# A change to a kernel

A Trainium2 kernel in raw Bass. Each change is traced through the code before it is run; then its result is given, and at the end why.

## The inputs

From the reference program:

~~~python
kernel_name = 'mk_xattn_ffn_d1_seqx_r4_b2c291'
~~~

The reference program's inputs, by name, type and shape:

~~~text
x: float32 [32, 128, 256]
ctx_1024: float32 [32, 128, 256]
itok_BxS_8_8191: int32 [32, 128]
itok_BxS2_1_8191: int32 [32, 128]
mask_BxSxS2_if1: int32 [32, 128, 128]
L0_xattn_W_q: float32 [256, 256]
L0_xattn_W_k: float32 [256, 256]
L0_xattn_W_v: float32 [256, 256]
L0_xattn_W_o: float32 [256, 256]
L0_ffn_W_exp: float32 [256, 1024]
L0_ffn_b_exp: float32 [1024]
L0_ffn_up_weights: float32 [10, 512, 2, 2]
L0_ffn_up_bias: float32 [1024]
L0_ffn_down_weights: float32 [10, 512, 2, 2]
L0_ffn_W_con: float32 [1024, 256]
L0_ffn_b_con: float32 [256]
L0_ffn_down_bias: float32 [256]
~~~

## The kernel

This version passes the check below. Parts that the changes do not touch are left out, as marked.

~~~python
from collections import namedtuple
from functools import partial
from contextlib import ExitStack
import concourse.bass as bass
from concourse import mybir
ALU = mybir.AluOpType
ACT = mybir.ActivationFunctionType
AX_X = mybir.AxisListType.X
F32 = mybir.dt.float32
F32R = mybir.dt.float32r
BF16 = mybir.dt.bfloat16
I32 = mybir.dt.int32
P = 128
BATCHES = 32
DM = 256
KD = DM // P
HEADS, HD = 16, 16
HID = 1024
HC = HID // P
GB = 4
G = BATCHES // GB
GT = GB * P
BLOCK_STAGES = 7
MIX_STAGES = 3
PARTS = 3
HH = 8
VW = 32
EPS = 1e-5
MASKED = -(2.0 ** 100)
SCORE_ROWS = 6 * HD + 2 * PARTS
SCORE_ROWS_M = SCORE_ROWS + PARTS
HID_BUFS = 4
LAG = 2
MIX_TMP = 2
STACK_DMAS = 8
FACTOR_AT = [HC * (2 ** (k + 1) - 2) for k in range(BLOCK_STAGES)]
FACTOR_N = HC * (2 ** (BLOCK_STAGES + 1) - 2)
MIX_UP = [(k, blk * 2 * s + sub, blk * 2 * s + sub + s, blk * s + sub)
          for k, s in enumerate((1, 2, 4)) for blk in range(HC // (2 * s)) for sub in range(s)]
MIX_DOWN = [x for k in (2, 1, 0) for x in MIX_UP if x[0] == k]
def build(nc, x, ctx_t, masks, pos, slopes, w_attn, w_exp_t, w_con, up_bias, out_bias,
          up_factors, down_factors, up_mix, down_mix, ones, out):
    part_scr = nc.dram_tensor("part_scr", (2, 2, PARTS, DM, GT), BF16).ap()
    pos_scr = nc.dram_tensor("pos_scr", (2, PARTS, P, GT), BF16).ap()
    max_scr = nc.dram_tensor("max_scr", (GB, PARTS * HEADS, P), BF16).ap()
    with ExitStack() as stack:
        def sb(name, shape, dt=F32):
            return stack.enter_context(nc.sbuf_tensor(name, shape, dt))
        def sem(name):
            return stack.enter_context(nc.semaphore(name))
        def region(name, *lives):
            tensors, size = [], 0
            for n, life in enumerate(lives):
                words = 0
                with ExitStack() as at_start:
                    for m, (shape, dt) in enumerate(life):
                        tensors.append(at_start.enter_context(nc.sbuf_tensor(f"{name}_{n}_{m}", [P, *shape], dt)))
# ... lines 58 to 95 left out
        values_1 = sb("values1", [P, GB, HEADS, VW])
        mix_tmp = sb("mix_tmp", [P, MIX_TMP, DM + 1])
        tokens = ((KD, GT), F32R)
        weight = ((KD, DM), F32R)
# ... lines 100 to 119 left out
        psum = stack.enter_context(nc.psum_tensor("psum", [P, 8, 512], F32))
        wa_in = [sem(f"wa_in{w}") for w in range(4)]
        pos_in = sem("pos_in")
        all_masks_in, squares_done, least_found, rows_found, masked_full, masked_ready = (
            sem(n) for n in ("all_masks_in", "squares_done", "least_found", "rows_found", "masked_full", "masked_ready"))
        small_in = sem("small_in")
        wc_in = sem("wc_in")
        wet_in = sem("wet_in")
        factors_in = sem("factors_in")
        waits_passed = sem("waits_passed")
        x_in = [sem(f"x_in{r}") for r in range(2)]
        ctx_in = sem("ctx_in")
        mask_in = sem("mask_in")
        ident_ready = sem("ident_ready")
        ones_ready = sem("ones_ready")
        ones_in = [sem(f"ones_in{r}") for r in range(2)]
        w_high = sem("w_high")
        w_split = sem("w_split")
        pos_val, pos_hi, pos_rest, pos_mid, pos_split = (sem(f"pos_{n}") for n in ("val", "hi", "rest", "mid", "split"))
        pos_stored = sem("pos_stored")
        grow = sem("grow")
        pre_full = sem("pre_full")
        pre_free = sem("pre_free")
        mix_first = sem("mix_first")
        mix_out = sem("mix_out")
        made_full = sem("made_full")
        made_high = sem("made_high")
        made_free = sem("made_free")
        bias_ready = sem("bias_ready")
        stats_done, var_done, eps_done, rstd_done, xn_done = (
            sem(f"{n}_done") for n in ("stats", "var", "eps", "rstd", "xn"))
        bank_full = [[sem(f"bank_full{s}{c}") for c in range(2)] for s in range(2)]
        bank_free = [[sem(f"bank_free{s}{c}") for c in range(2)] for s in range(2)]
        pair_full = [sem(f"pair_full{c}") for c in range(2)]
        pair_free = [sem(f"pair_free{c}") for c in range(2)]
        turn_full = sem("turn_full")
        turn_free = sem("turn_free")
        pv_full = sem("pv_full")
        pv_free = sem("pv_free")
        x_high, a_high, ctx_high = (
            sem(n) for n in ("x_high", "a_high", "ctx_high"))
        ctx_split = [sem(f"ctx_split{c}") for c in range(2)]
        part1_done, part2_done, parts_done = (
            sem(n) for n in ("part1_done", "part2_done", "parts_done"))
        parts_stored = [sem(f"{side}_parts_stored") for side in ("q", "k")]
# ... lines 165 to 183 left out
        FIRST_STEP, LOOP_STEP, LOOP_TURNS, LAST_STEP = -2, 1, 2, G
        BUTTERFLIES = {G - 2: "down mixes", G - 1: "up mixes", G: "products"}
        def stages(step):
            return [g if 0 <= g < G else None for g in (step, step - 1, step + 2, step + 1)]
        SCORE_T = [("exp", 1, 2 * GB), ("max", 0, 0), ("turn_x", 2, 1), ("query", 2, 1)]
        SCORE = [("max", 0, 2 * GB), ("value", 3, 1), ("output", 1, 1)]
        PAIR = [("key", 3, 1), ("attn", 1, 1)]
        def counts(uses):
            table, done = {}, 0
            for step in range(FIRST_STEP, LAST_STEP + 1):
                for name, stage, number in uses:
                    g = stages(step)[stage]
                    if g is not None:
                        table[name, g] = done
                        done += GB if (name, g) == ("max", 0) else number
            return table
        slot_table = [counts(SCORE_T), counts(SCORE)]
        pair_table = counts(PAIR)
        turn_table, turned = {}, 0
        for step in range(FIRST_STEP, LAST_STEP + 1):
            here = [(n, g) for n, g in zip(("rows", "heads"), stages(step)) if g is not None]
            for n, g in here:
                turn_table[n, g] = (turned + (len(here) == 2 and n == "rows"), len(here))
            turned += GB * len(here)
        def at(table, name, g):
            value = table[name, g.start]
            if isinstance(g.turn, int) and g.turn == 0 and isinstance(g.n, int):
                return value
            by = table[name, g.start + 2] - value
            return value + by * g.turn
        def turn_at(name, g, b):
            first, by = turn_table[name, g.start]
            if isinstance(g.n, int):
                return first + by * b
            return first + by * b + 2 * GB * 2 * g.turn
        def wait(eng, s, value):
            if not (isinstance(value, int) and value <= 0):
                eng.wait_ge(s, value)
        def wait_apart(eng, s, value):
            if isinstance(value, int):
                wait(eng, s, value)
            else:
                eng.wait_ge(s, value)
                eng.sem_inc(waits_passed, 1)
        def groups(first, turn=0):
            return [None if g is None else Group(g + 2 * turn, g, turn) for g in stages(first)]
        def opening(step):
            for j in range(FIRST_STEP, 0):
                step(None, *groups(j))
        def pipeline(eng, step, begin=0):
            for j in range(begin, LOOP_STEP):
                step(None, *groups(j))
            with eng.Fori(0, LOOP_TURNS) as turn:
                step(None, *groups(LOOP_STEP, turn))
                step(None, *groups(LOOP_STEP + 1, turn))
            for j in range(LOOP_STEP + 2 * LOOP_TURNS, LAST_STEP + 1):
                step(BUTTERFLIES.get(j), *groups(j))
        def norm_stats(g, batches):
            xg = x_all[:, bass.ds(GB * g, GB), :]
            for b in batches:
                last = nc.vector.bn_stats(stats[:, b, :], xg[:, b, :])
                if b == GB - 1:
                    last.then_inc(stats_done, 1)
        def norm_measure(dve, n):
            wait_apart(dve, stats_done, n + 1)
            for b in range(GB):
                last = nc.vector.bn_aggr(mean_var[:, b, :], stats[:, b, :])
            last.then_inc(var_done, 1)
        def norm_apply(dve, g, n, batches=range(GB)):
            xg = x_all[:, bass.ds(GB * g, GB), :]
            if batches[0] == 0:
                dve.wait_ge(rstd_done, n + 1)
            for b in batches:
                last = nc.vector.tensor_scalar(xn[:, b, :], xg[:, b, :], mean_var[:, b, 0:1], rstd[:, b:b + 1],
                                               ALU.subtract, ALU.mult)
                if b == GB - 1:
                    last.then_inc(xn_done, 1)
        def norm_rstd(pool, n):
            wait_apart(pool, var_done, n + 1)
            nc.gpsimd.tensor_scalar(var_eps[:, :], mean_var[:, :, 1], EPS, None, ALU.add).then_inc(eps_done, 1)
            wait_apart(pool, eps_done, n + 1)
            nc.gpsimd.tensor_tensor(rstd[:, :], var_eps[:, :], neg_half[:, :], ALU.pow).then_inc(rstd_done, 1)
        T = [psum[:, c, :] for c in range(2)]
        def turn_ffn_tokens(pe, g):
            pe.wait_ge(xn_done, g + 1 + G)
            for c in range(2):
                wait(pe, t_free[c], g)
                for b in range(GB):
                    last = nc.tensor.transpose(T[c][:, b * P:(b + 1) * P], xn[:, b, c * P:(c + 1) * P], ident[:, :])
                last.then_inc(t_full[c], 1)
        def take_ffn_tokens(act, g):
            for c in range(2):
                act.wait_ge(t_full[c], g + 1)
                nc.scalar.activation(xh[:, c, :], T[c], ACT.Copy).then_inc(t_high, 1)
        def split_ffn_tokens(dve, g):
            for c in range(2):
                dve.wait_ge(t_high, 2 * g + c + 1)
                nc.vector.tensor_tensor(xl[:, c, :], T[c], xh[:, c, :].bitcast(F32), ALU.subtract)\
                    .then_inc(t_free[c], 1)
        def mixes():
            for d, (bufs, plan) in ((1, ([mix_spare[:, :, 0:DM], down_a], MIX_DOWN)), (0, ([mix_spare, wet], MIX_UP))):
                for n, (k, a, b, pair) in enumerate(plan):
                    src, dst = bufs[n // 4 % 2], bufs[1 - n // 4 % 2]
                    w = mixw[d][:, k, pair, :]
                    wa0, wb0, wa1, wb1 = (0, 1, 2, 3) if d == 0 else (0, 2, 1, 3)
                    yield src, dst, a, b, a, w[:, wa0:wa0 + 1], w[:, wb0:wb0 + 1]
                    yield src, dst, a, b, b, w[:, wa1:wa1 + 1], w[:, wb1:wb1 + 1]
        PRODUCT_TURNS = (0, 1, 3, 4, 6)
        all_mixes = list(enumerate(mixes()))
        N_MIX = len(all_mixes) // 2
        STAGE_MIX = N_MIX // MIX_STAGES
        DOWN_MIX_TURNS = (0, 0, 0, 0, 4, 9, 14, 19, 24)
        def mix_turn(butterfly, i):
            if butterfly == "down mixes":
                return all_mixes[DOWN_MIX_TURNS[i]:DOWN_MIX_TURNS[i + 1]]
            if butterfly == "up mixes":
                return all_mixes[N_MIX + 3 * i:N_MIX + 3 * (i + 1)]
            return []
        def mix_source_ready(eng, n):
            if n == 0:
                eng.wait_ge(small_in, 48)
                eng.wait_ge(wc_in, 16)
                eng.wait_ge(parts_done, 4 * G)
            elif n == N_MIX:
                eng.wait_ge(pre_free, HC // 2)
            elif n % STAGE_MIX == 0:
                eng.wait_ge(mix_out, n)
        last_block = (BLOCK_STAGES - 1) % 2
        SLOT = [psum[:, 0:2, :], psum[:, 2:4, :]]
        PV, TURN = psum[:, 4, :], psum[:, 5, :]
        PAIR_BANK = [psum[:, 6, :], psum[:, 7, :]]
        HALF_TOKENS = [slice(0, GT // 2), slice(GT // 2, GT)]
        flat = "p a b -> p (a b)"
        made_pieces = [(w1h[:, k, :], w1l[:, k, :]) for k in range(KD)]
        made_pieces += [(blocks[1 - last_block].rearrange(flat), None)]
        made_pieces += [tuple(w[:, c:c + HC // 2, :].rearrange(flat) for w in (w2h, w2l)) for c in (0, HC // 2)]
        def use(s, name, g):
            return at(slot_table[s], name, g)
        def max_use(g, i):
            return (i % 2, use(i % 2, "max", g) + i // 2) if g.start == 0 else (1, use(1, "max", g) + i)
        def bank_is_full(eng, s, name, g, c):
            eng.wait_ge(bank_full[s][c], use(s, name, g) + 1)
        def round_of(g):
            return g.start // 2 + g.turn
        with nc.Block() as block:
            @block.sync
            def _(sp):
                def load_x(g, n_round):
                    sp.dma_start(x_all[:, bass.ds(GB * g, GB), :],
                                 x[bass.ds(GB * g, GB)].rearrange("b p n -> p b n")).then_inc(x_in[n_round], 16)
                def load_ctx(g):
                    sp.dma_start(ctx_raw[:], ctx_t[bass.ds(g, 1)].rearrange("g p k n -> p (g k) n"))\
                        .then_inc(ctx_in, 16)
                def store_parts(g, pieces):
                    for n in pieces:
                        wait_apart(sp, parts_done, 4 * g.n + n + 1)
                        side, m = n // 2, n % 2
                        sp.dma_start(part_scr[g.start % 2, side, :, m * P:(m + 1) * P, :].rearrange("a p n -> p a n"),
                                     parts[:, n]).then_inc(parts_stored[side], 16)
                def store_max(g, b):
                    wait_apart(sp, turn_free, turn_at("rows", g, b) + 1)
                    sp.dma_start(max_scr[b], max_rows[:, b, :]).then_inc(max_stored[b], 16)
                def load_max(g, b):
                    wait_apart(sp, max_stored[b], 16 * (g.n + 1))
                    sp.dma_start(q_stack[g.start % 2][SCORE_ROWS:SCORE_ROWS_M, :, b * P:(b + 1) * P],
                                 max_scr[b].rearrange("(a h) n -> a h n", a=PARTS)).then_inc(max_in[b], 16)
                def load_stacks(g, attend, half):
                    r = g.start % 2
                    if half == 0:
# ... lines 353 to 357 left out
                        for side in range(2):
                            wait_apart(sp, parts_stored[side], 32 * (g.n + 1))
                    if attend is not None:
                        wait_apart(sp, bank_full[0][1], use(0, "exp", attend) + GB * (half + 1))
                    tok = HALF_TOKENS[half]
                    for side, st, pieces in ((0, q_stack[r], [(0, 0, 3), (3, 0, 2), (5, 0, 1)]),
                                             (1, k_stack[r], [(0, 0, 3), (3, 1, 2), (5, 2, 1)])):
                        scr = part_scr[r, side].rearrange("a (i h) n -> (a i) h n", h=HEADS)
                        for row, part, n in pieces:
                            if side == 0 or n == 1:
                                src = scr[HD * part:HD * (part + n), :, tok]
                            else:
                                src = scr[None, HD * part:HD * (part + 1), :, tok].to_broadcast([n, HD, HEADS, GT // 2])
                            sp.dma_start(st[HD * row:HD * (row + n), :, tok], src).then_inc(stack_in[r][half], 16)
                        row = 6 * HD + (PARTS if side == 0 else 0)
                        sp.dma_start(st[row:row + PARTS, :, tok], pos_scr[side][:, bass.ds(HEADS * g.n, HEADS), tok])\
                            .then_inc(stack_in[r][half], 16)
                def step(butterfly, maxima, attend, project, value):
                    if attend:
                        store_max(attend, GB - 1)
                    def with_max(store=None, load=None):
                        if maxima and store is not None:
                            store_max(maxima, store)
                        if maxima and load is not None:
                            load_max(maxima, load)
                    if project and project.start + 1 < G:
                        load_x(project.n + 1, (project.start + 1) % 2)
                    if attend:
                        load_max(attend, GB - 1)
                    if value and value.start == G - 1:
                        sp.wait_ge(bank_full[0][1], use(0, "query", value) + 1)
                        sp.dma_start(mix_spare[:, :, 0:DM], w_con).then_inc(wc_in, 16)
                    if value:
                        store_parts(value, (2, 3))
                    if butterfly == "down mixes":
                        sp.wait_ge(parts_stored[1], 32 * G)
                        sp.dma_start(factors[:], up_factors).then_inc(factors_in, 16)
                        sp.dma_start(wet[:], w_exp_t).then_inc(wet_in, 16)
                    with_max(store=0)
                    if value:
                        load_stacks(value, attend, 0)
                    with_max(load=0)
                    with_max(store=1)
                    if value:
                        load_stacks(value, attend, 1)
                    with_max(load=1)
                    with_max(store=2)
                    g = project
                    if g:
                        wait_apart(sp, mask_ready, g.n)
                        sp.dma_start(mask_raw[:].rearrange("p s b n -> p (s b) n"),
                                     masks[bass.ds(g.n, 1)].rearrange("g p s b n -> p (g s b) n"))\
                            .then_inc(mask_in, 16)
                    with_max(load=2)
                    if g and g.start + 1 < G:
                        for half in range(2):
                            wait_apart(sp, ctx_split[half], g.n + 1)
                        load_ctx(g.n + 1)
                    if project and project.start == 0:
                        sp.wait_ge(pos_split, 1)
                        for side in range(2):
                            sp.dma_start(pos_scr[side].rearrange("a p n -> p a n"), posp[:, side]).then_inc(pos_stored, 16)
                    if g:
                        r = g.start % 2
                        for half in range(2):
                            wait_apart(sp, stack_in[r][half], 16 * STACK_DMAS * round_of(g))
                        store_parts(g, (0, 1))
                    if butterfly == "down mixes":
                        sp.wait_ge(grow, BLOCK_STAGES - 1)
                        sp.dma_start(factors[:], down_factors).then_inc(factors_in, 16)
                def load_ones(r):
                    for t, a, b in ((q_stack[r], 6 * HD, 6 * HD + PARTS), (k_stack[r], 6 * HD + PARTS, SCORE_ROWS_M)):
                        sp.dma_start(t[a:b].rearrange("p h n -> p (h n)"), ones[0:b - a, :]).then_inc(ones_in[r], 16)
# ... lines 431 to 435 left out
                sp.dma_start(posi[:], pos).then_inc(pos_in, 16)
                for t, src in ((slope, slopes), (outb, out_bias)):
                    sp.dma_start(t[:], src).then_inc(pos_in, 16)
                sp.dma_start(all_masks.rearrange("p (g b n) -> p g (b n)", g=G, n=P),
                             masks[:, :, 0].rearrange("g p b n -> p g (b n)")).then_inc(all_masks_in, 16)
                for t, src in ((mixw[0], up_mix), (mixw[1], down_mix), (upb, up_bias)):
                    sp.dma_start(t[:], src).then_inc(small_in, 16)
                load_ones(0)
                opening(step)
# ... lines 445 to 449 left out
                for b in range(GB):
                    sp.wait_ge(max_in[b], 16 * G)
            @block.gpsimd
            def _(pool):
                nc.gpsimd.memset(neg_half[:, :], -0.5).then_inc(ident_ready, 1)
                nc.gpsimd.memset(ident[:, :], 0.0).then_inc(ident_ready, 1)
                pool.wait_ge(ident_ready, 2)
                nc.gpsimd.affine_select(out=ident[:, :], in_=ident[:, :], compare_op=ALU.not_equal, fill=1.0,
                                        base=0, pattern=[[-1, P]], channel_multiplier=1).then_inc(ident_ready, 1)
                pool.wait_ge(ident_ready, 3)
                nc.gpsimd.tensor_copy(ident_bf[:, :], ident[:, :]).then_inc(ident_ready, 1)
                def third_parts(g, pieces):
                    for n in pieces:
                        wait_apart(pool, part2_done, 4 * g.n + n + 1)
                        nc.gpsimd.tensor_tensor(parts[:, n, 2], rest[:, n % 2], parts[:, n, 1], ALU.subtract)\
                            .then_inc(parts_done, 1)
                def split_max(g, b):
                    n = 4 * g.n + b + 1
                    nm, t = neg_max[:, b, :], m_tmp[:, b]
                    wait_apart(pool, bank_free[1][1], max_use(g, 2 * b + 1)[1] + 1)
                    nc.gpsimd.tensor_scalar(t[:, 0], nm, 2.0 ** 40, None, ALU.mult).then_inc(m_over, 1)
                    wait_apart(pool, m_over, n)
                    nc.gpsimd.tensor_scalar(t[:, 1], t[:, 0], 0.0, None, ALU.mult).then_inc(m_zero, 1)
                    wait_apart(pool, m_zero, n)
                    nc.gpsimd.tensor_tensor(t[:, 2], nm, t[:, 1], ALU.add).then_inc(m_safe, 1)
                    wait_apart(pool, m_safe, n)
                    nc.gpsimd.tensor_copy(m_parts[:, b, 0], t[:, 2]).then_inc(m_hi, 1)
                    wait_apart(pool, m_hi, n)
                    nc.gpsimd.tensor_tensor(t[:, 3], t[:, 2], m_parts[:, b, 0], ALU.subtract).then_inc(m_rest, 1)
                    wait_apart(pool, m_rest, n)
                    nc.gpsimd.tensor_copy(m_parts[:, b, 1], t[:, 3]).then_inc(m_mid, 1)
                    wait_apart(pool, m_mid, n)
                    nc.gpsimd.tensor_tensor(m_parts[:, b, 2], t[:, 3], m_parts[:, b, 1], ALU.subtract)\
                        .then_inc(m_split, 1)
                def step(butterfly, maxima, attend, project, value):
                    if project and not maxima:
                        norm_rstd(pool, project.n)
                    for b in range(GB):
                        if maxima:
                            split_max(maxima, b)
                        if value and b == 0:
                            third_parts(value, (2,))
                        if project and maxima and b == 0:
                            norm_rstd(pool, project.n)
                        if value and b == 0:
                            third_parts(value, (3,))
                    if butterfly == "products":
                        norm_rstd(pool, G)
                    if project and project.start == 0:
                        for r in range(2):
                            nc.gpsimd.memset(values[r][:], 1.0).then_inc(ones_ready, 1)
                    if project:
                        wait_apart(pool, ctx_high, 2 * project.n + 1)
                        nc.gpsimd.tensor_tensor(cl[:, 0], ctx_raw[:, 0], ch[:, 0].bitcast(F32), ALU.subtract)\
                            .then_inc(ctx_split[0], 1)
                        third_parts(project, (0, 1))
                opening(step)
                pipeline(pool, step)
            @block.scalar
            def _(act):
                def exp(g, i):
                    for q in range(2):
                        act.wait_ge(bank_full[0][q], use(0, "exp", g) + i + 1)
                        if i >= 2 and q == 0:
                            act.wait_ge(pv_full, 8 * g.n + i - 1)
                        nc.scalar.activation(exps[i % 2][:, 4 * q:4 * q + 4, :].rearrange("p h n -> p (h n)"),
                                             SLOT[0][:, q, :], ACT.Exp).then_inc(bank_free[0][q], 1)
                def take_heads(g, b):
                    act.wait_ge(pv_full, 8 * g.n + 2 * b + 2)
                    if b >= 2:
                        act.wait_ge(turn_full, turn_at("heads", g, b - 2) + 1)
                    nc.scalar.activation(heads_t[b % 2][:], PV, ACT.Copy).then_inc(pv_free, 1)
                def take_rows(g, b):
                    act.wait_ge(turn_full, turn_at("rows", g, b) + 1)
                    nc.scalar.activation(max_rows[:, b, :], TURN.bitcast(BF16)[0:PARTS * HEADS, 0:P],
                                         ACT.Copy).then_inc(turn_free, 1)
                def take_values(g, c):
                    bank_is_full(act, 1, "value", g, c)
                    nc.scalar.activation(values[g.start % 2][:, 2 * c:2 * c + 2, :, 0:HD],
                                         SLOT[1][:, c, :].rearrange("p (b h d) -> p b h d", b=2, h=HEADS),
                                         ACT.Copy).then_inc(bank_free[1][c], 1)
                def first_part(g, n):
                    if n % 2 == 0:
                        wait(act, parts_stored[n // 2], 32 * g.n)
                    if n < 2:
                        bank_is_full(act, 0, "query", g, n)
                    else:
                        act.wait_ge(pair_full[n - 2], at(pair_table, "key", g) + 1)
                    src = SLOT[0][:, n, :] if n < 2 else PAIR_BANK[n - 2]
                    nc.scalar.activation(parts[:, n, 0], src, ACT.Copy,
                                         scale=HD ** -0.5 if n < 2 else 1.0).then_inc(part1_done, 1)
                def second_part(g, n):
                    if n < 2:
                        s, count = bank_free[0][n], use(0, "query", g)
                    else:
                        s, count = pair_free[n - 2], at(pair_table, "key", g)
                    act.wait_ge(s, count + 1)
                    nc.scalar.activation(parts[:, n, 1], rest[:, n % 2], ACT.Copy).then_inc(part2_done, 1)
                def take_blocks(n):
                    if n == 0:
                        act.wait_ge(mix_out, N_MIX)
                    act.wait_ge(pre_full, n + 1)
                    nc.scalar.activation(mix_spare[:, 2 * n:2 * n + 2, :], SLOT[0][:, :, 0:DM + 1], ACT.Copy)\
                        .then_inc(pre_free, 1)
                def take_product(n):
                    act.wait_ge(made_full, n + 1)
                    nc.scalar.activation(made_pieces[n][0], SLOT[1].rearrange("p a n -> p (a n)"), ACT.Copy)\
                        .then_inc(made_high, 1)
                for w in range(4):
                    act.wait_ge(wa_in[w], 16)
                    nc.scalar.activation(w_high_part[w][:], wa[:, w], ACT.Copy).then_inc(w_high, 1)
                def step(butterfly, maxima, attend, project, value):
                    if project and project.start == 1:
                        act.wait_ge(all_masks_in, 16)
                        nc.scalar.activation(mask_squares, all_masks, ACT.Square).then_inc(squares_done, 1)
                    for i in range(2 * GB):
                        if attend:
                            exp(attend, i)
                        if attend and i == 0:
                            take_rows(attend, GB - 1)
                        if attend and i >= 2 and i % 2 == 0:
                            take_heads(attend, i // 2 - 1)
                        if value and i < 2:
                            first_part(value, 2 + i)
                        if value and 2 <= i < 4:
                            second_part(value, i)
                        if maxima and i in (4, 6):
                            take_rows(maxima, i // 2 - 2)
                        for n, (src, dst, a, b, o, wfirst, wsecond) in mix_turn(butterfly, i):
                            mix_source_ready(act, n)
                            if n >= MIX_TMP:
                                act.wait_ge(mix_out, n - MIX_TMP + 1)
                            nc.scalar.activation(mix_tmp[:, n % MIX_TMP, 0:src.shape[2]], src[:, a, :], ACT.Copy,
                                                 scale=wfirst).then_inc(mix_first, 1)
                        if butterfly == "products" and i in PRODUCT_TURNS:
                            take_product(PRODUCT_TURNS.index(i))
                    if attend:
                        take_heads(attend, GB - 1)
                    if project:
                        for c in range(2):
                            bank_is_full(act, 0, "turn_x", project, c)
                            nc.scalar.activation(xh[:, c, :], SLOT[0][:, c, :], ACT.Copy).then_inc(x_high, 1)
                    if maxima:
                        take_rows(maxima, 2)
                    if value:
                        if value.start < 2:
                            act.wait_ge(ones_ready, 2)
                        take_values(value, 0)
                    if butterfly == "down mixes":
                        take_blocks(0)
                    if value:
                        take_values(value, 1)
                    if butterfly == "down mixes":
                        take_blocks(1)
                    if attend:
# ... lines 605 to 624 left out
            def _(dve):
                turned = TURN.rearrange("p (h v) -> p h v", v=VW)
                def reduce_max(g, i):
                    b, s = divmod(i, 2)
                    slot, count = max_use(g, i)
                    for q in range(2):
                        dve.wait_ge(bank_full[slot][q], count + 1)
                        h = s * HH + 4 * q
                        nc.vector.tensor_reduce(neg_max[:, b, h:h + 4], SLOT[slot][:, q, :].rearrange("p (h n) -> p h n", n=P),
                                                AX_X, ALU.max, negate=True).then_inc(bank_free[slot][q], 1)
                def normalise(g, b):
                    n = 4 * g.n + b + 1
                    dve.wait_ge(turn_full, turn_at("heads", g, b) + 1)
                    nc.vector.tensor_scalar(den[:, b % 2], turned[:, :, HD], 1.0, None, ALU.add)\
                        .then_inc(den_done, 1)
                    dve.wait_ge(den_done, n)
                    nc.vector.reciprocal(recip[:, b % 2], den[:, b % 2]).then_inc(recip_done, 1)
                    dve.wait_ge(recip_done, n)
                    nc.vector.tensor_tensor(attn[:, b].rearrange("p (h d) -> p h d", d=HD), turned[:, :, 0:HD],
                                            recip[:, b % 2][:, :, None].to_broadcast([P, HEADS, HD]),
                                            ALU.mult).then_inc(turn_free, 1)
                def make_rest(g, n):
                    dve.wait_ge(part1_done, 4 * g.n + n + 1)
                    wait(dve, parts_done, 4 * g.n + n - 1)
                    src = SLOT[0][:, n, :] if n < 2 else PAIR_BANK[n - 2]
                    nc.vector.scalar_tensor_tensor(rest[:, n % 2], src, HD ** -0.5 if n < 2 else 1.0,
                                                   parts[:, n, 0], ALU.mult, ALU.subtract)\
                        .then_inc((*bank_free[0], *pair_free)[n], 1)
                def grow_blocks(d, k):
# ... lines 654 to 664 left out
                    fac = factors[:, FACTOR_AT[k]:FACTOR_AT[k] + 2 * HC * n].rearrange("p (c o j) -> p c o j", c=HC, o=2)
                    dst = blocks[k % 2].rearrange("p c j -> p (c j)")[:, 0:2 * HC * n].rearrange(
                        "p (c o j) -> p c o j", c=HC, o=2)
                    nc.vector.tensor_tensor(dst, prev[:, :, None, :].to_broadcast([P, HC, 2, n]), fac, ALU.mult)\
                        .then_inc(grow, 1)
                def split_product_low(n):
                    dve.wait_ge(made_high, n + 1)
                    high, low = made_pieces[n]
                    nc.vector.tensor_tensor(low, SLOT[1].rearrange("p a n -> p (a n)"), high.bitcast(F32), ALU.subtract)\
                        .then_inc(made_free, 1)
                def split_weight(w):
                    dve.wait_ge(w_high, w + 1)
                    nc.vector.tensor_tensor(w_low_part[w][:], wa[:, w], w_high_part[w][:].bitcast(F32), ALU.subtract)\
                        .then_inc(w_split, 1)
                def split_positions():
                    dve.wait_ge(pos_in, 48)
                    for side in range(2):
                        nc.vector.tensor_scalar(posf[:, side], posi[:, side], slope[:, side:side + 1], None,
                                                ALU.mult).then_inc(pos_val, 1)
                    dve.wait_ge(pos_val, 2)
                    nc.vector.tensor_copy(posp[:, :, 0], posf[:]).then_inc(pos_hi, 1)
# ... lines 686 to 692 left out
                def step(butterfly, maxima, attend, project, value):
                    if project:
                        dve.wait_ge(x_in[project.start % 2], 16 * (round_of(project) + 1))
                    for i in range(2 * GB):
                        if maxima:
                            reduce_max(maxima, i)
                        if project and not maxima and i == 1:
                            norm_apply(dve, project.n, project.n)
                        if value and i in (1, 2):
                            make_rest(value, i + 1)
                        if attend and i >= 3 and i % 2:
                            normalise(attend, (i - 3) // 2)
                        if project and maxima and i < 2:
                            norm_stats(project.n, range(2 * i, 2 * i + 2))
                        if project and i == (2 if maxima else 0):
                            if not maxima:
                                norm_stats(project.n, range(GB))
                            norm_measure(dve, project.n)
                            if project.start == 0:
                                split_weight(0)
                        if project and maxima and i in (4, 5):
                            norm_apply(dve, project.n, project.n, range(2 * i - 8, 2 * i - 6))
                        for n, (src, dst, a, b, o, wfirst, wsecond) in mix_turn(butterfly, i):
                            mix_source_ready(dve, n)
                            dve.wait_ge(mix_first, n + 1)
                            nc.vector.scalar_tensor_tensor(dst[:, o, :], src[:, b, :], wsecond,
                                                           mix_tmp[:, n % MIX_TMP, 0:src.shape[2]], ALU.mult,
                                                           ALU.add).then_inc(mix_out, 1)
                        if butterfly == "down mixes":
                            for k in {6: (1, 2, 3), 7: (4, 5)}.get(i, ()):
                                grow_blocks(0, k)
                        if butterfly == "products" and i == 0:
                            dve.wait_ge(mix_out, 2 * N_MIX)
                            nc.vector.tensor_tensor(hid_bias[:], wet[:, :, DM], upb[:], ALU.add).then_inc(bias_ready, 1)
                        if butterfly == "products" and i - 1 in PRODUCT_TURNS and i != 4:
                            split_product_low(PRODUCT_TURNS.index(i - 1))
                        if butterfly == "products" and i == 2:
                            norm_stats(0, range(GB))
                            norm_measure(dve, G)
                        if butterfly == "products" and i == 6:
                            norm_apply(dve, 0, G)
                    if butterfly == "down mixes":
                        grow_blocks(0, BLOCK_STAGES - 1)
                    if project:
                        if project.start == 0:
                            split_weight(1)
# ... lines 739 to 763 left out
                    if value:
                        dve.wait_ge(mask_in, 16 * (value.n + 1))
                        nc.vector.tensor_scalar(mask_add[value.start % 2][:], mask_raw[:], 0.0, MASKED,
                                                ALU.is_equal, ALU.mult).then_inc(mask_ready, 1)
                    if project:
                        for n in range(2):
# ... lines 770 to 779 left out
                dve.wait_ge(least_found, 1)
                nc.vector.tensor_scalar(row_masked[:], row_least[:], 0.0, None, ALU.is_equal).then_inc(rows_found, 1)
                dve.wait_ge(masked_full, 1)
                nc.vector.tensor_scalar(masked[:], TURN[:, 0:GB], -2.0, None, ALU.mult).then_inc(masked_ready, 1)
                pipeline(dve, step)
            @block.tensor
            def _(pe):
# ... lines 787 to 804 left out
                def weigh(g, i):
                    b, s = divmod(i, 2)
                    if s == 0 and b:
                        pe.wait_ge(pv_free, 4 * g.n + b)
                    for k in range(HH):
                        if k % 4 == 0:
                            pe.wait_ge(bank_free[0][k // 4], use(0, "exp", g) + i + 1)
                        h = s * HH + k
                        j = k % 4
                        last = nc.tensor.matmul(PV[VW * j:VW * (j + 1), (h // 4) * P:(h // 4 + 1) * P],
                                                values[g.start % 2][:, b, h, :], exps[s][:, k, :], start=True, stop=True)
                    last.then_inc(pv_full, 1)
                def turn_heads(g, b):
                    pe.wait_ge(pv_free, 4 * g.n + b + 1)
                    wait(pe, turn_free, turn_at("heads", g, b))
                    for q in range(4):
                        last = nc.tensor.transpose(TURN[:, q * P:(q + 1) * P],
                                                   heads_t[b % 2][:, q * P:(q + 1) * P], ident[:, :])
                    last.then_inc(turn_full, 1)
                def turn_attn(g, b):
                    pe.wait_ge(turn_free, turn_at("heads", g, b) + 1)
                    for c in range(2):
                        if b == 0:
                            wait(pe, pair_free[c], at(pair_table, "attn", g))
                        last = nc.tensor.transpose(PAIR_BANK[c][:, b * P:(b + 1) * P],
                                                   attn[:, b, c * P:(c + 1) * P], ident[:, :])
                        if b == GB - 1:
                            last.then_inc(pair_full[c], 1)
                def turn_max(g, b):
                    pe.wait_ge(m_split, 4 * g.n + b + 1)
                    wait_apart(pe, turn_free, turn_at("rows", g, b))
                    nc.tensor.transpose(TURN.bitcast(BF16)[0:PARTS * HEADS, 0:P],
                                        m_parts[:, b].rearrange("p a h -> p (a h)"), ident_bf[:, :])\
                        .then_inc(turn_full, 1)
                def turn_others(maxima, attend, i):
                    if maxima and i in (4, 6, 8):
                        turn_max(maxima, i // 2 - 2)
                    if attend and i in (4, 6, 8, 10):
                        turn_attn(attend, i // 2 - 2)
                def split_product(dst, pairs, first_in_bank):
                    terms = [(l, r_) for (lh, ll), (rh, rl) in pairs for l, r_ in ((lh, rh), (ll, rh), (lh, rl))]
                    for i, (l, r_) in enumerate(terms):
                        last = nc.tensor.matmul(dst, l, r_, start=(first_in_bank and i == 0),
                                                stop=(i == len(terms) - 1), skip_group_check=True)
                    return last
                def tokens_product(name, g, c, a_h, a_l, w):
                    wait(pe, bank_free[1][c], use(1, name, g))
                    if c == 0 and g.start == 0:
                        pe.wait_ge(w_split, w + 1)
                    for j in range(2):
                        tok = slice((2 * c + j) * P, (2 * c + j + 1) * P)
                        last = split_product(SLOT[1][:, c, j * DM:(j + 1) * DM],
                                             [((a_h[:, k, tok], a_l[:, k, tok]), (w_high_part[w][:, k, :], w_low_part[w][:, k, :]))
                                              for k in range(KD)], j == 0)
                    last.then_inc(bank_full[1][c], 1)
                def projection(dst, m, w, a_h, a_l):
                    cols = slice(m * P, (m + 1) * P)
                    return split_product(dst, [((w_high_part[w][:, k, cols], w_low_part[w][:, k, cols]), (a_h[:, k, :], a_l[:, k, :]))
                                               for k in range(KD)], True)
                def turn_tokens(g):
                    pe.wait_ge(xn_done, g.n + 1)
                    for c in range(2):
                        wait(pe, bank_free[0][c], use(0, "turn_x", g))
                        for b in range(GB):
                            last = nc.tensor.transpose(SLOT[0][:, c, b * P:(b + 1) * P], xn[:, b, c * P:(c + 1) * P],
                                                       ident[:, :])
                        last.then_inc(bank_full[0][c], 1)
                def exp_blocks(g, n):
                    if n == 0:
                        pe.wait_ge(wet_in, 16)
                        pe.wait_ge(grow, BLOCK_STAGES - 1)
                        pe.wait_ge(bank_free[0][1], use(0, "exp", g) + 2 * GB)
                    else:
                        pe.wait_ge(pre_free, n)
                    for c in range(2):
                        last = nc.tensor.matmul(SLOT[0][:, c, 0:DM + 1], blocks[last_block][:, 2 * n + c, :],
                                                wet[:, 2 * n + c, :], start=True, stop=True)
                    last.then_inc(pre_full, 1)
                def make_product(g, n):
                    if n == 0:
                        pe.wait_ge(bank_free[1][1], use(1, "output", g))
                        pe.wait_ge(mix_out, 2 * N_MIX)
                    elif n == 3:
                        pe.wait_ge(made_high, 3)
# ... lines 889 to 986 left out
        HB = [psum[:, i, :] for i in (2, 3, 6, 7)]
        Y = [psum[:, 4 + c, :] for c in range(2)]
        with nc.Block() as block:
            @block.sync
            def _(sp):
                with sp.Fori(0, G) as g:
                    wait_apart(sp, y_done, 2 * g + 2)
                    sp.dma_start(out[bass.ds(GB * g, GB)].rearrange("b p n -> p b n"), y_out[:]).then_inc(stored, 16)
                sp.wait_ge(stored, 16 * G)
            @block.gpsimd
            def _(pool):
                def residual(g):
                    wait_apart(pool, stored, 16 * g)
                    nc.gpsimd.tensor_tensor(x_res[:], x_all[:, bass.ds(GB * g, GB), :],
                                            bias_sum[:, None, :].to_broadcast([P, GB, DM]), ALU.add)\
                        .then_inc(res_ready, 1)
                residual(0)
                with pool.Fori(1, G) as g:
                    norm_rstd(pool, g + G)
                    residual(g)
            @block.scalar
            def _(act):
                def hidden(g):
                    for c in range(HC):
                        act.wait_ge(h_full, 8 * g + c + 1)
                        buf = c % HID_BUFS
                        if c >= HID_BUFS:
                            act.wait_ge(ffn_used, 8 * g + c - HID_BUFS + 1)
                        nc.scalar.activation(gf[:, buf], HB[buf], ACT.Gelu, bias=hid_bias[:, c:c + 1])
                        nc.scalar.activation(gh[:, buf], HB[buf], ACT.Gelu, bias=hid_bias[:, c:c + 1])\
                            .then_inc(g_done, 1)
# ... lines 1018 to 1023 left out
                def hidden(g, chunks):
                    for c in chunks:
                        dve.wait_ge(g_done, 8 * g + c + 1)
                        buf = c % HID_BUFS
                        nc.vector.tensor_tensor(gl[:, buf], gf[:, buf], gh[:, buf].bitcast(F32), ALU.subtract)\
                            .then_inc(g_split, 1)
                def finish(g):
                    dve.wait_ge(res_ready, g + 1)
                    dve.wait_ge(ffn_used, 8 * g + 8)
                    for c in range(2):
                        nc.vector.tensor_tensor(y_out[:, 2 * c:2 * c + 2].rearrange("p b n -> p (b n)"), Y[c],
                                                x_res[:, 2 * c:2 * c + 2].rearrange("p b n -> p (b n)"), ALU.add)\
                            .then_inc(y_done, 1)
# ... lines 1037 to 1049 left out
                def up(g, c):
                    if c >= HID_BUFS:
                        pe.wait_ge(g_done, 8 * g + c - HID_BUFS + 1)
                    n = 0
                    cols = slice(c * P, (c + 1) * P)
                    for k in range(KD):
                        for w, t in ((w1h, xh), (w1l, xh), (w1h, xl)):
                            last = nc.tensor.matmul(HB[c % HID_BUFS], w[:, k, cols], t[:, k, :], start=(n == 0),
                                                    stop=(n == 5))
                            n += 1
                    last.then_inc(h_full, 1)
                def down(g, c):
                    pe.wait_ge(g_split, 8 * g + c + 1)
                    for b in range(GB):
                        tok = slice(b * P, (b + 1) * P)
                        for i, (t, w) in enumerate(((gh, w2h), (gl, w2h), (gh, w2l))):
                            last = nc.tensor.matmul(Y[b // 2][:, (b % 2) * DM:(b % 2 + 1) * DM], t[:, c % HID_BUFS, tok],
                                                    w[:, c, :], start=(c == 0 and i == 0 and b % 2 == 0),
                                                    stop=(c == HC - 1 and i == 2), skip_group_check=True)
                    last.then_inc(ffn_used, 1)
                def group_ffn(g, ahead):
                    for c in range(2):
                        pe.wait_ge(t_free[c], g + 1)
                    for c in range(HC):
                        up(g, c)
                        if c >= LAG and c < HC - 1:
                            down(g, c - LAG)
                    if ahead:
                        turn_ffn_tokens(pe, g + 1)
                    for c in range(HC - 1 - LAG, HC):
                        down(g, c)
# ... lines 1081 to 1083 left out
def _mix_weights(w, np):
    out = np.empty((P, MIX_STAGES, HC // 2, 4), w.dtype)
    for k, _, _, pair in MIX_UP:
        out[:, k, pair] = w[BLOCK_STAGES + k, pair * P:(pair + 1) * P].reshape(P, 4)
    return out
def _block_factors(w, np):
    i = np.arange(P)[:, None, None, None]
    c = np.arange(HC)[None, :, None, None]
    out = []
    for k in range(BLOCK_STAGES):
        o = np.arange(2)[None, None, :, None]
        low = np.arange(2 ** k)[None, None, None, :]
        pair = (c * P + i >> (k + 1)) * 2 ** k + low
        out.append(w[k][pair, o, (i >> k) & 1].reshape(P, -1))
    return np.concatenate(out, 1)
def kernel(x, ctx_1024, itok_BxS_8_8191, itok_BxS2_1_8191, mask_BxSxS2_if1, L0_xattn_W_q, L0_xattn_W_k,
# ... lines 1100 to 1104 left out
    def arr(a):
        return np.asarray(a)
# ... lines 1107 to 1110 left out
    def by_chunk(a):
        return a.reshape(-1, P, a.shape[-1]).transpose(1, 0, 2)
    def side_order(w):
        return w.T.reshape(DM, HEADS, HD).transpose(0, 2, 1).reshape(DM, DM)
    weights = [side_order(arr(L0_xattn_W_q)), side_order(arr(L0_xattn_W_k)), arr(L0_xattn_W_v).T, arr(L0_xattn_W_o).T]
    arrays = {
# ... lines 1117 to 1120 left out
        "slopes": np.tile(np.stack([-slope, slope], 1), (G, 1)),
# ... lines 1122 to 1134 left out
    args = [nc.dram_tensor(f"in_{n}", a.shape, mybir.dt.from_np(a.dtype), kind="ExternalInput").ap()
            for n, a in arrays.items()]
    args.append(nc.dram_tensor("out_x", (BATCHES, P, DM), F32, kind="ExternalOutput").ap())
# ... lines 1138 to 1141 left out
~~~

## The check

Each version is built for the chip and then run in the instruction-level simulator with its race detector on. The run must end, and the outputs must be finite and agree with the reference within bounds. A version can fail by a data race, a semaphore race, a deadlock, NaN or inf, wrong values, a read of memory that it has not written, or a refusal by the build. The simulator fills memory that was never written with NaN and refuses most reads of bytes that still belong to an earlier tile.

## Change 1, to the kernel above

~~~diff
--- before.py
+++ after.py
@@ -140,7 +140,7 @@
         grow = sem("grow")
         pre_full = sem("pre_full")
         pre_free = sem("pre_free")
-        mix_first = sem("mix_first")
+        mix_first = [sem(f"mix_first{r}") for r in range(2)]
         mix_out = sem("mix_out")
         made_full = sem("made_full")
         made_high = sem("made_high")
@@ -299,6 +299,8 @@
             if butterfly == "up mixes":
                 return all_mixes[N_MIX + 3 * i:N_MIX + 3 * (i + 1)]
             return []
+        def pool_multiplies(n):
+            return n % 2 == 1 and n >= N_MIX
         def mix_source_ready(eng, n):
             if n == 0:
                 eng.wait_ge(small_in, 48)
@@ -493,6 +495,13 @@
                             norm_rstd(pool, project.n)
                         if value and b == 0:
                             third_parts(value, (3,))
+                        for n, (src, dst, a, b2, o, wfirst, wsecond) in mix_turn(butterfly, 2 * b) + mix_turn(butterfly, 2 * b + 1):
+                            if pool_multiplies(n):
+                                mix_source_ready(pool, n)
+                                if n >= MIX_TMP:
+                                    pool.wait_ge(mix_out, n - MIX_TMP + 1)
+                                nc.gpsimd.tensor_scalar(mix_tmp[:, n % MIX_TMP, 0:src.shape[2]], src[:, a, :], wfirst,
+                                                        None, ALU.mult).then_inc(mix_first[n % MIX_TMP], 1)
                     if butterfly == "products":
                         norm_rstd(pool, G)
                     if project and project.start == 0:
@@ -576,11 +585,13 @@
                         if maxima and i in (4, 6):
                             take_rows(maxima, i // 2 - 2)
                         for n, (src, dst, a, b, o, wfirst, wsecond) in mix_turn(butterfly, i):
+                            if pool_multiplies(n):
+                                continue
                             mix_source_ready(act, n)
                             if n >= MIX_TMP:
                                 act.wait_ge(mix_out, n - MIX_TMP + 1)
                             nc.scalar.activation(mix_tmp[:, n % MIX_TMP, 0:src.shape[2]], src[:, a, :], ACT.Copy,
-                                                 scale=wfirst).then_inc(mix_first, 1)
+                                                 scale=wfirst).then_inc(mix_first[n % MIX_TMP], 1)
                         if butterfly == "products" and i in PRODUCT_TURNS:
                             take_product(PRODUCT_TURNS.index(i))
                     if attend:
@@ -714,7 +725,7 @@
                             norm_apply(dve, project.n, project.n, range(2 * i - 8, 2 * i - 6))
                         for n, (src, dst, a, b, o, wfirst, wsecond) in mix_turn(butterfly, i):
                             mix_source_ready(dve, n)
-                            dve.wait_ge(mix_first, n + 1)
+                            dve.wait_ge(mix_first[n % MIX_TMP], n // MIX_TMP + 1)
                             nc.vector.scalar_tensor_tensor(dst[:, o, :], src[:, b, :], wsecond,
                                                            mix_tmp[:, n % MIX_TMP, 0:src.shape[2]], ALU.mult,
                                                            ALU.add).then_inc(mix_out, 1)
~~~

### Trace

1. The hunks, in the diff's order.
 - Semaphores: `mix_first` becomes a list of two.
 - New helper: `pool_multiplies(n)` is true for odd n at or above `N_MIX`.
 - Pool `step`: inside `for b in range(GB)`, after `split_max` and `third_parts`, mixes of turns 2b and 2b+1 may run as `nc.gpsimd.tensor_scalar` into `mix_tmp[:, n % MIX_TMP, ...]`. They wait on `mix_out` and increment `mix_first[n % MIX_TMP]`.
 - Scalar `step`: it skips those n, and the others increment `mix_first[n % MIX_TMP]`.
 - Vector `step`: the wait becomes `mix_first[n % MIX_TMP]` at `n // MIX_TMP + 1`.

2. Sizes. With HC = 8, `MIX_UP` has 4 pairs for each of k = 0, 1, 2, so 12 pairs. Each pair yields two mixes, so each direction has 24 and `all_mixes` has 48. Hence `N_MIX` = 24 and `STAGE_MIX` = 8. Down mixes are n = 0..23, in step G-2 = 6. Up mixes are n = 24..47, in step 7, three per turn: turn 0 has 24, 25, 26; turn 1 has 27, 28, 29; turn 7 has 45, 46, 47. The Pool takes 25, 27, ..., 47. For b = 0 it walks turns 0 and 1 and takes 25, 27 and 29; for b = 3 it takes 43, 45 and 47. Each odd n is covered once, and ScalarE skips exactly the same ones.

3. Semaphore counts. Is a `mix_first` wait met by the wrong increment?
 - `mix_first[0]` is raised by ScalarE only, for n = 0, 2, ..., 46, and n = 24 waits for 13, the 13th even mix.
 - `mix_first[1]` is raised by ScalarE for 1, 3, ..., 23 (12 increments), then by the Pool from 25 on. The wait for n = 25 is `25 // 2 + 1` = 13.
 - The Pool's increment for n = 25 follows `pool.wait_ge(mix_out, n - MIX_TMP + 1)`, that is 24. VectorE raises `mix_out` to 24 only at mix 23, after its own wait for `mix_first[1]` >= 12.
 - A middle trip: n = 35 waits for 18, and the Pool waits for `mix_out` >= 34. The last: n = 47 waits for 24, with `mix_out` >= 46.
 The change of writer on slot 1 is ordered, so no semaphore race follows.

4. Reuse of `mix_tmp`. Slot 1 at n = 25 was last read by VectorE mix 23. The Pool's wait for `mix_out` >= 24 covers that read, and later odd n repeat the argument with n-2.

5. Legality. The added instruction multiplies an SBUF operand by a `[P, 1]` scalar `wfirst` and writes float32 `mix_tmp` in SBUF. No PSUM is touched, so the Trainium skill's rule that GPSIMD cannot access PSUM (PSUM — Partial Sum Buffer) is kept. The loop names `a` and `b2` leave the outer `b` alone. No space is added except one semaphore.

6. Sources of the Pool's first mix. n = 25 reads `mix_spare[:, a, :]`, since plan index 1 gives `bufs[0]`. Those bytes come from `take_blocks`, which raises `pre_free`. Does the Pool wait for it? `mix_source_ready` waits for `pre_free` only at `n == N_MIX` = 24, an even n which the Pool never takes. At n = 25, `n % STAGE_MIX` is 1, so no wait comes from there. `mix_out` >= 24 marks the end of the down mixes, which is what `take_blocks(0)` itself waits for before overwriting `mix_spare`. By these waits alone the read could overlap that write. Stage starts 32 and 40 are even too, so there the Pool has only the n-1 condition. Whether n = 25 is reached at all depends on the Pool's preceding instructions, followed next.

7. Pool neighbours in step 7. `stages(7)` gives maxima = 7, attend = 6, project = None (9), value = None (8). For b = 0 the Pool runs `split_max(maxima, 0)` first, and only then the added loop. `split_max` opens with `wait_apart(pool, bank_free[1][1], max_use(g, 2 * b + 1)[1] + 1)`.
 - Count for slot 1 from `SCORE`: step -1 adds value 0 (total 1); step 0 adds 4 maxima and a value (total 6); each step 1..6 adds 8 + 1 + 1 = 10. The base for the maxima of group 7 is therefore 66.
 - `max_use(7, 1)` is (1, 67), so the Pool waits for `bank_free[1][1]` >= 68.

8. Who brings it to 68? In step 7, `reduce_max(7, 0)` raises the semaphore to 67 and `reduce_max(7, 1)` to 68. The remaining use in that step, the output of group 6, has a table count after all 8 maxima (74), so it does not stand in for the second maximum.

9. VectorE order in step 7. Within `for i in range(2 * GB)` the code is `reduce_max(maxima, i)`, then the attend work, then the mixes of turn i. So the queue is: `reduce_max(7, 0)`, mix 24, mix 25, mix 26, `reduce_max(7, 1)`, and so on. Mix 25 is preceded by `dve.wait_ge(mix_first[n % MIX_TMP], n // MIX_TMP + 1)`, that is `mix_first[1]` >= 13. The Trainium skill (TensorE: Matmul & The Clock Gate) calls VectorE's queue strict FIFO, and the wait stands ahead of `reduce_max(7, 1)` in its instruction stream.

10. Can the wait for 13 be met another way? ScalarE supplied 12 in the down mixes. In the up mixes it does `continue` for odd n, so its increments go to `mix_first[0]` only. The 13th comes from the Pool's n = 25 alone, and that instruction follows `split_max(7, 0)`, which waits for 68. The cycle is:
 - Pool: `bank_free[1][1]` >= 68, needs `reduce_max(7, 1)`;
 - VectorE: stopped before mix 25 at `mix_first[1]` >= 13, needs the Pool's n = 25;
 - Pool: n = 25 lies behind `split_max(7, 0)`.
 Before the change ScalarE did the multiply of n = 25, and it did not depend on `split_max`, so the cycle is new.

11. Correction to step 6: the possible overlap on `mix_spare` is not met in this run, because the Pool never issues n = 25. ScalarE also stops, at n = 26, on `mix_out` >= 25.

12. Other branches. In steps 6 and earlier `pool_multiplies` is false for every mix, so the Pool loop emits nothing. In step 8 `mix_turn` returns an empty list. The left-out parts of `step` lie outside the printed turn loops of VectorE and the Pool, so the order used here is printed in full.

13. Weighing. The cycle between Pool and VectorE in step 7 holds on every schedule, because each side is in program order on one engine. The missing `pre_free` wait lies behind it and the counting is sound, so the forecast is that the run stops in the up mixes with VectorE, Pool and ScalarE waiting for ever.

Verdict before the run: it deadlocks (chance of passing: 3 in 100).

### Result

The version deadlocked.

~~~text
DeadlockException: Deadlock detected!
simulate(): machine quiescent with 64 timeline(s) still parked — deadlock:
  core 0 I-1112: parked on SemWait { wait: SyncWait { sync_type: semaphore, id: 154, ant_name: Some("bank_free11"), wait_mode: sem_ge_imm, wait_value: Some(68), wait_reg: None }, receive_overhead_ns: 35 }
  core 0 I-1842: parked on SemWait { wait: SyncWait { sync_type: semaphore, id: 137, ant_name: Some("mix_out"), wait_mode: sem_ge_imm, wait_value: Some(27), wait_reg: None }, receive_overhead_ns: 8 }
  core 0 I-2813: parked on SemWait { wait: SyncWait { sync_type: semaphore, id: 136, ant_name: Some("mix_first1"), wait_mode: sem_ge_imm, wait_value: Some(13), wait_reg: None }, receive_overhead_ns: 7 }
[cut]
~~~

## Trying a fix

Step 10 found it: `bank_free11` at 68 is the Pool in `split_max(7, 0)`, `mix_first1` at 13 VectorE before mix 25. `mix_out` at 27 is ScalarE at n = 28, not 26 as step 11 says. Step 6's missing `pre_free` wait is mended too. The message is cut.

~~~diff
--- before.py
+++ after.py
@@ -307,5 +307,5 @@
                 eng.wait_ge(wc_in, 16)
                 eng.wait_ge(parts_done, 4 * G)
-            elif n == N_MIX:
+            elif n in (N_MIX, N_MIX + 1):
                 eng.wait_ge(pre_free, HC // 2)
             elif n % STAGE_MIX == 0:
@@ -461,4 +461,12 @@
                 pool.wait_ge(ident_ready, 3)
                 nc.gpsimd.tensor_copy(ident_bf[:, :], ident[:, :]).then_inc(ident_ready, 1)
+                def multiply_mixes(butterfly, i):
+                    for n, (src, dst, a, b, o, wfirst, wsecond) in mix_turn(butterfly, i):
+                        if pool_multiplies(n):
+                            mix_source_ready(pool, n)
+                            if n >= MIX_TMP:
+                                pool.wait_ge(mix_out, n - MIX_TMP + 1)
+                            nc.gpsimd.tensor_scalar(mix_tmp[:, n % MIX_TMP, 0:src.shape[2]], src[:, a, :], wfirst,
+                                                    None, ALU.mult).then_inc(mix_first[n % MIX_TMP], 1)
                 def third_parts(g, pieces):
                     for n in pieces:
@@ -488,4 +496,5 @@
                         norm_rstd(pool, project.n)
                     for b in range(GB):
+                        multiply_mixes(butterfly, 2 * b)
                         if maxima:
                             split_max(maxima, b)
@@ -496,11 +505,5 @@
                         if value and b == 0:
                             third_parts(value, (3,))
-                        for n, (src, dst, a, b2, o, wfirst, wsecond) in mix_turn(butterfly, 2 * b) + mix_turn(butterfly, 2 * b + 1):
-                            if pool_multiplies(n):
-                                mix_source_ready(pool, n)
-                                if n >= MIX_TMP:
-                                    pool.wait_ge(mix_out, n - MIX_TMP + 1)
-                                nc.gpsimd.tensor_scalar(mix_tmp[:, n % MIX_TMP, 0:src.shape[2]], src[:, a, :], wfirst,
-                                                        None, ALU.mult).then_inc(mix_first[n % MIX_TMP], 1)
+                        multiply_mixes(butterfly, 2 * b + 1)
                     if butterfly == "products":
                         norm_rstd(pool, G)
~~~

The Pool now multiplies turn 2b before `split_max(7, b)` and turn 2b + 1 after it, matching VectorE, which runs those mixes on either side of `reduce_max(7, 2b + 1)`. The `pre_free` wait for 4 at n = 25 orders the read after `take_blocks`. The mix counts are unchanged, and `turn_max(7, 0)` needs only the first split. A left-out dependence of TensorE or a hidden race remains the main risk, so passing is likely. Chance of passing: 88 in 100.

The patched version passed the check.

The run confirms that the cycle is gone and that the reordered waits are race-free in the simulator; the patched version was not run on a chip. It cures the fault, and the Pool still takes every odd up mix. Each split now waits behind the Pool's one mix of the even turn just before it. The added `pre_free` wait was not tested alone. VectorE repeats it at n = 25, so it could sit in the Pool's helper instead.

## Why change 1 failed

The deciding rule comes from the code: an instruction behind an unmet wait on its engine cannot supply that wait. Before the change ScalarE, which reaches n = 25 without waiting for `split_max(7, 0)`, supplied the product. The Trainium skill (PSUM) calls the VectorE and GpSimdE queues strict FIFO, and its hang page lists unsatisfiable waits as a cause, so a chip would hang too (not run).

The trace in hindsight. The forecast before the first run was right. Steps 7 to 10 decided it.

Step 11 is false in "ScalarE also stops, at n = 26, on `mix_out` >= 25": mix 24 completes and brings `mix_out` to 25, so n = 26 passes. ScalarE skips 27 and stops at n = 28.

The missing `pre_free` wait of step 6 was never reached in the failing run. The patched version has that wait, since `mix_source_ready` now tests for `N_MIX + 1` as well. Step 6 is also false in "plan index 1": each plan entry yields two mixes, so n = 25 is the second mix of plan index 0. The source is `bufs[0]`, `mix_spare`, all the same.

To carry over. When one of a chain of operations moves to another engine, check each wait already ahead of it on that engine: whether the increment it needs comes, directly or through other engines, from an instruction that lies behind the consumer's wait for the moved operation.
